# Graph attention, linear mixing, causal attention and a top-2 expert layer

A Trainium2 kernel in raw Bass, and a series of changes to it. Each change is traced through the code, then its result is given.

The kernel runs 625 rows as five tiles of 125 partitions through graph attention, a linear-attention mixer, causal attention with rotary embedding and a routed top-2 expert feed-forward layer. The Vector queue builds one-hot edge tiles in `ring` and the PE multiplies them into counts in banks 0 and 1 of `ps`, with `oh_built` and `oh_used` passing tiles back and forth. The causal attention is software-pipelined over 20 steps `n`, in which transposes, logits and ranks share the eight PSUM banks. Routed rows are scattered by Pool to `xg` in DRAM, processed in blocks of 128, and added into `acc` by accumulating DMAs. Each engine runs its own queue, and explicit semaphore waits carry every order between queues.

## The inputs

The reference program's inputs, by name, type and shape:

~~~text
x: float32 [625, 256]
src: int32 [20000]
dst: int32 [20000]
L0_gnn_Wq: float32 [256, 256]
L0_gnn_bq: float32 [256]
L0_gnn_Wk: float32 [256, 256]
L0_gnn_bk: float32 [256]
L0_gnn_Wv: float32 [256, 256]
L0_gnn_bv: float32 [256]
L0_gnn_Wskip: float32 [256, 256]
L0_gnn_bskip: float32 [256]
L0_gnn_gamma: float32 [256]
L0_gnn_beta_ln: float32 [256]
L0_mix_w_qkv: float32 [1536, 256]
L0_mix_w_out: float32 [256, 512]
L0_mix_b_out: float32 [256]
L0_ffn_ln1_w: float32 [256]
L0_ffn_ln2_w: float32 [256]
L0_ffn_wq: float32 [256, 256]
L0_ffn_wk: float32 [128, 256]
L0_ffn_wv: float32 [128, 256]
L0_ffn_wo: float32 [256, 256]
L0_ffn_router_w: float32 [8, 256]
L0_ffn_w1: float32 [8, 682, 256]
L0_ffn_w2: float32 [8, 256, 682]
L0_ffn_w3: float32 [8, 682, 256]
~~~

## The kernel

This version passes the check below. Parts that the changes do not touch are left out, as marked.

~~~python
import numpy as np
import concourse.bass as bass
from concourse import mybir
from contextlib import ExitStack
fp32 = mybir.dt.float32
bf16 = mybir.dt.bfloat16
fp16 = mybir.dt.float16
i32 = mybir.dt.int32
u32 = mybir.dt.uint32
ALU = mybir.AluOpType
ACT = mybir.ActivationFunctionType
AX = mybir.AxisListType
N, D = 625, 256
NT, TP = 5, 125
KC = D // 128
H, C = 4, 64
EDGES = 20000
ET = EDGES // TP
EG = 5
NG = ET // EG
SLOTS = 4
MH = 8
MI = MH * C
NE, HID = 8, 682
HH = HID // 2
HC = 3
HCW = (128, 128, HH - 256)
MAXB = 17
NB = MAXB + 1
CAP = 640
RW = D + 2
XROWS = NE * CAP + 128
EPS = 1e-5
EPS_RMS = 1e-6
BIG = 1e30
def build(nc, x, edge_groups, edge_src, edge_dst, w_gnn, b_gnn_qk, b_gnn_vs, w_mix_kv, w_mix_q,
          w_mix_out, rows, w_ffn_qkv, w_ffn_o, ln1_col, w_router, w13, w2, c_f32, c_bf16, c_iota,
          c_rope, c_row, c_pad, out):
    xg = nc.dram_tensor("xg_scratch", (XROWS, RW), fp32, kind="Internal").ap()
    acc = nc.dram_tensor("acc_scratch", (N + 128, D), fp32, kind="Internal").ap()
    ctx = ExitStack()
    with ctx:
        def sb(name, shape, dt=fp32):
            return ctx.enter_context(nc.sbuf_tensor(name, shape, dt))
        def sem(name):
            return ctx.enter_context(nc.semaphore(name))
# ... lines 47 to 55 left out
        NLATE = 5
        late_flat = W13[:, NE - NLATE:NE, :, :].rearrange("p e k n -> p (e k n)")
        VS = late_flat[0:TP, 0:2560].rearrange("p (i n) -> p i n", i=NT)
        gqkT = late_flat[:, 2560:5060].rearrange("p (m n) -> p m n", m=4)
        edge_mask = late_flat[:, 5060:6624].bitcast(bf16)[0:TP, 0:3125].rearrange("p (i n) -> p i n", i=NT)
        X = late_flat[0:TP, 6624:7904].rearrange("p (i n) -> p i n", i=NT)
# ... lines 62 to 69 left out
        CM = sb("CM", [128, 4352])
        AT = CM[0:TP, 0:1250].rearrange("p (u j n) -> p u j n", u=2, j=NT)
# ... lines 72 to 81 left out
        NEARLY = 3
        ring = W13[:, 0:NEARLY, :, :].rearrange("p e k n -> p (e k n)")[0:TP, 0:SLOTS * EG * 384].bitcast(fp16)
        ring = ring.rearrange("p (s k n) -> p s k n", s=SLOTS, k=EG)
        QKV_MEM = sb("QKV_MEM", [128, 3140])
        QKT = QKV_MEM[:, 0:1875].rearrange("p (m n) -> p m n", m=3)
# ... lines 87 to 89 left out
        ER = sb("ER", [128, 1888])
        E = ER[0:TP, 0:1875].rearrange("p (s n) -> p s n", s=3)
# ... lines 92 to 139 left out
        blki = sb("blki", [1, 2 * NB + 4], i32)
        slot_w = sb("slot_w", [128, 2])
        slot_id = sb("slot_id", [128, 2], i32)
        ps = ctx.enter_context(nc.psum_tensor("ps", [128, 8, 512], fp32))
        def flat(b, n=1024):
            return ps[:, b:b + (n + 511) // 512, :].rearrange("p b n -> p (b n)")[:, 0:n]
        ld_x, ld_const, ld_edges, ld_gnn, ld_mix, ld_ffn, ld_rows = (
            sem(n) for n in ("ld_x", "ld_const", "ld_edges", "ld_gnn", "ld_mix", "ld_ffn", "ld_rows"))
        ld_w, ld_late, xg_emptied = sem("ld_w"), sem("ld_late"), sem("xg_emptied")
        ld_pad, acc_emptied, acc_stored = sem("ld_pad"), sem("acc_emptied"), sem("acc_stored")
        link_dve, link_pool = sem("link_dve"), sem("link_pool")
        consts_set = sem("consts_set")
        var1, rstd1, xn_done, xnT_ps, xnT_done = (
            sem(n) for n in ("var1", "rstd1", "xn_done", "xnT_ps", "xnT_done"))
# ... lines 154 to 171 left out
        S2_ps, max2_done, exp2_done, ET_ps, ET_done, AV2_done, y_done, O2_used = (
            sem(n) for n in ("S2_ps", "max2_done", "exp2_done", "ET_ps", "ET_done", "AV2_done",
                             "y_done", "O2_used"))
        yT_ps, yT_done, wo_ps, x2_done = (sem(n) for n in ("yT_ps", "yT_done", "wo_ps", "x2_done"))
        ms3, r3, flat_done, flatT_ps, flatT_done, logit_ps = (
            sem(n) for n in ("ms3", "r3", "flat_done", "flatT_ps", "flatT_done", "logit_ps"))
        rmax_done, rexp_done, sel_done, rank_ps, rank_used, blk_done, slot_done = (
            sem(n) for n in ("rmax_done", "rexp_done", "sel_done", "rank_ps", "rank_used", "blk_done",
                             "slot_done"))
        scattered = [sem("scattered0"), sem("scattered1")]
        xblk_ld = [sem("xblk_ld0"), sem("xblk_ld1")]
        y_added, last_y_added, y_free = sem("y_added"), sem("last_y_added"), sem("y_free")
        y_seen = sem("y_seen")
        mxT_ps, mxT_done, ab_ps, silu_done, g_done, gT_ps, gT_copied, y_ps, y_copied = (
            sem(n) for n in ("mxT_ps", "mxT_done", "ab_ps", "silu_done", "g_done", "gT_ps",
                             "gT_copied", "y_ps", "y_copied"))
        res_done, meta_done, out_stored = sem("res_done"), sem("meta_done"), sem("out_stored")
        block = ctx.enter_context(nc.Block())
        MIX_OUT = (9, 11, 13, 15, 17)
        FT_BANK = (5, 5, 7, 0, 2)
        LG_BANK = (5, 5, 1, 1, 3)
        def R(i, a, n):
            return rt[:, 64 * (i + 1) + a:64 * (i + 1) + a + n]
        def sel_of(i):
            return rt[:, 840 + 4 * i:844 + 4 * i].bitcast(bf16)
        HALVES = ((0, 313), (313, 625))
        @block.sync
        def _(sp):
            sp.dma_start(X, x.rearrange("(i p) c -> p i c", p=TP)).then_inc(ld_x, 16)
            sp.dma_start(cf[:, :], c_f32).then_inc(ld_const, 16)
            sp.dma_start(edgesg, edge_groups).then_inc(ld_edges, 16)
            sp.dma_start(crow[:, :], c_row).then_inc(ld_edges, 16)
            sp.dma_start(dsti, edge_dst).then_inc(ld_edges, 16)
            sp.dma_start(srci, edge_src).then_inc(ld_edges, 16)
            sp.dma_start(iota16, c_iota.partition_broadcast(TP)).then_inc(ld_edges, 16)
            sp.dma_start(wgnn, w_gnn).then_inc(ld_gnn, 16)
            sp.dma_start(bqk[:, :], b_gnn_qk).then_inc(ld_gnn, 16)
            sp.dma_start(bvs, b_gnn_vs.partition_broadcast(TP)).then_inc(ld_gnn, 16)
            sp.dma_start(wkv, w_mix_kv).then_inc(ld_mix, 16)
            sp.dma_start(wmq, w_mix_q).then_inc(ld_mix, 16)
            sp.dma_start(wmo, w_mix_out).then_inc(ld_mix, 16)
            sp.dma_start(rowv, rows[0:3, :].partition_broadcast(TP)).then_inc(ld_rows, 16)
            sp.dma_start(ln2, rows[3, :].partition_broadcast(TP)).then_inc(ld_rows, 16)
            sp.dma_start(cbf[:, :], c_bf16).then_inc(ld_const, 16)
            sp.dma_start(rope, c_rope).then_inc(ld_const, 16)
            sp.dma_start(wqkv, w_ffn_qkv).then_inc(ld_ffn, 16)
            sp.dma_start(wo[:, :, :], w_ffn_o).then_inc(ld_ffn, 16)
            sp.dma_start(wr[:, :, :], w_router).then_inc(ld_ffn, 16)
            sp.dma_start(ln1c[:, :], ln1_col).then_inc(ld_ffn, 16)
            for e in range(NEARLY, NE - NLATE):
                sp.dma_start(W13[:, e, :, :], w13[:, e, :, :]).then_inc(ld_w, 16)
            sp.dma_start(pad, c_pad).then_inc(ld_pad, 16)
            sp.wait_ge(ld_pad, 16)
            sp.dma_start(xg.rearrange("(j p) c -> p j c", p=128),
                         pad.unsqueeze(1).to_broadcast([128, XROWS // 128, RW])).then_inc(xg_emptied, 16)
            sp.dma_start(acc[N:N + 128, :], pad[:, 0:D]).then_inc(acc_emptied, 16)
            sp.wait_ge(cnt_ps, NT)
            for e in range(NEARLY):
# ... lines 230 to 238 left out
            sp.wait_ge(xg_emptied, 16)
            sp.wait_ge(acc_emptied, 16)
            sp.wait_ge(var2, 1)
            for e in range(NE - NLATE, NE):
                sp.dma_start(W13[:, e, :, :], w13[:, e, :, :]).then_inc(ld_late, 16)
            for i in range(NT):
                sp.wait_ge(res_done, i + 1)
                sp.dma_start(acc[i * TP:(i + 1) * TP, :], x1[:, i, :]).then_inc(acc_stored, 16)
            def rows_of(s):
                return sp.value_load(blki[0:1, bass.ds(s + NB, 1)], min_val=0, max_val=NE * CAP)
            sp.wait_ge(blk_done, 1)
            iters = sp.value_load(blki[0:1, 2 * NB:2 * NB + 1], min_val=1, max_val=(MAXB - 1) // 2)
            first, second = rows_of(0), rows_of(1)
            sp.wait_ge(scattered[0], 32 * 3)
            sp.wait_ge(scattered[1], 32 * 2)
            sp.dma_start(xblk[:, 0, :], xg[bass.ds(first, 128), :]).then_inc(xblk_ld[0], 16)
            sp.dma_start(xblk[:, 1, :], xg[bass.ds(second, 128), :]).then_inc(xblk_ld[1], 16)
            with sp.Fori(0, iters) as m:
                for u, s in ((0, 2 * m + 1), (1, 2 * m + 2)):
                    row = rows_of(s + 1)
                    sp.wait_ge(mxT_ps, s)
                    sp.wait_ge(meta_done, s)
                    sp.dma_start(xblk[:, u, :], xg[bass.ds(row, 128), :]).then_inc(xblk_ld[u], 16)
            sp.wait_ge(last_y_added, 16)
            sp.dma_start(out, acc[0:N, :]).then_inc(out_stored, 16)
            sp.wait_ge(out_stored, 16)
        @block.gpsimd
        def _(pool):
            steps = [0]
            def link(ins):
                steps[0] += 1
                ins.then_inc(link_pool, 1)
                pool.wait_ge(link_pool, steps[0])
            nc.gpsimd.memset(powm[:, :], -0.5).then_inc(consts_set, 1)
            nc.gpsimd.memset(zero16, 0.0).then_inc(consts_set, 1)
            nc.gpsimd.memset(dbd, 0.0).then_inc(consts_set, 1)
            pool.wait_ge(consts_set, 3)
            pool.wait_ge(var1, 1)
            nc.gpsimd.tensor_tensor(rstd[:, 0:NT], v_eps[:, 0:NT], powm[:, 0:NT], ALU.pow).then_inc(rstd1, 1)
            pool.wait_ge(ld_gnn, 48)
            nc.gpsimd.tensor_scalar(bqk[:, 0:2], bqk[:, 0:2], -1.0 / 8.0, 0.0, ALU.mult, ALU.add).then_inc(bq_scaled, 1)
            pool.wait_ge(wmean_done, 1)
            wk3 = wkv.rearrange("p k (h c) -> p (k h) c", c=C)
            nc.gpsimd.tensor_tensor(wk3, wk3, wmean[:, :].unsqueeze(2).to_broadcast([128, 32, C]),
                                    ALU.subtract).then_inc(wkv_centred, 1)
            for i in range(NT):
                pool.wait_ge(vs_copied, i + 1)
                nc.gpsimd.tensor_tensor(VS[:, i, :], VS[:, i, :], bvs, ALU.add).then_inc(vs_done, 1)
            pool.wait_ge(ld_rows, 32)
            pool.wait_ge(ld_x, 16)
            link(nc.gpsimd.tensor_tensor(beta, beta, bout, ALU.add))
            for i in range(NT):
                nc.gpsimd.tensor_tensor(x1[:, i, :], X[:, i, :], beta, ALU.add).then_inc(xb_done, 1)
            def mask(i):
                pool.wait_ge(cnt_done, 2 * i + 2)
                nc.gpsimd.tensor_scalar(edge_mask[:, i, :], cnt[:, i, :], 0.0, BIG, ALU.is_equal,
                                        ALU.mult).then_inc(mask_done, 1)
            for i in range(NT - 1):
                mask(i)
            pool.wait_ge(sq_done, NT)
            link(nc.gpsimd.tensor_scalar(ss[:, :, :], ss[:, :, :], 1.0 / C, EPS, ALU.mult, ALU.add))
            link(nc.gpsimd.tensor_tensor(ssp[:, :, :], ss[:, :, 0:8], ss[:, :, 8:16], ALU.mult))
# ... lines 301 to 306 left out
            mask(NT - 1)
            pool.wait_ge(varg, 1)
            nc.gpsimd.tensor_tensor(rstd[:, 0:NT], v_eps[:, 0:NT], powm[:, 0:NT], ALU.pow).then_inc(rstdg, 1)
            pool.wait_ge(var2, 1)
            nc.gpsimd.tensor_tensor(rstd[:, :], v_eps[:, :], powm[:, 0:2 * NT], ALU.pow).then_inc(r2, 1)
            def scatter(i):
                pool.wait_ge(slot_done, i + 1)
                pool.wait_ge(xg_emptied, 16)
                for k in range(2):
                    nc.gpsimd.indirect_dma_start(
                        xg, bass.IndirectOffsetOnAxis(rti[:, 40 + 2 * i + k:41 + 2 * i + k], 0),
                        rowbuf[:, i % 2, k, :], None).then_inc(scattered[i % 2], 16)
            for i in range(NT):
                pool.wait_ge(ms3, i + 1)
                nc.gpsimd.tensor_tensor(rstd[:, i:i + 1], v_eps[:, i:i + 1], powm[:, i:i + 1], ALU.pow).then_inc(r3, 1)
                if i:
                    scatter(i - 1)
                if i < NT - 1:
                    nc.gpsimd.tensor_tensor(x1[:, i, :], x1[:, i, :], xn[:, i, :], ALU.add).then_inc(res_done, 1)
            scatter(NT - 1)
            nc.gpsimd.tensor_tensor(x1[:, NT - 1, :], x1[:, NT - 1, :], xn[:, NT - 1, :], ALU.add).then_inc(res_done, 1)
            pool.wait_ge(blk_done, 1)
            iters = pool.value_load(blki[0:1, 2 * NB:2 * NB + 1], min_val=1, max_val=(MAXB - 1) // 2)
            pool.wait_ge(acc_stored, 16 * NT)
            pool.wait_ge(acc_emptied, 16)
            def add_rows(u):
                pool.sem_inc(y_seen, 1)
                return nc.gpsimd.indirect_dma_start(
                    acc, bass.IndirectOffsetOnAxis(slot_id[:, u:u + 1], 0), yb[:, u, :], None,
                    compute_op=ALU.add)
            with pool.Fori(0, iters) as m:
                for u, s in ((0, 2 * m), (1, 2 * m + 1)):
                    pool.wait_ge(y_copied, s + 2)
                    add_rows(u).then_inc(y_added, 16)
                    pool.wait_ge(y_added, 16 * s + 16)
                    pool.sem_inc(y_free, 1)
            pool.wait_ge(y_copied, 2 * iters + 2)
            add_rows(0).then_inc(last_y_added, 16)
        @block.scalar
        def _(act):
# ... lines 347 to 356 left out
            def cnt_copy(b):
                act.wait_ge(cnt_ps, b + 1)
                if b == 0:
                    act.wait_ge(range_done, 1)
                nc.scalar.copy(cnt[:, b, 0:512], ps[0:TP, 0, :]).then_inc(cnt_done, 1)
                nc.scalar.copy(cnt[:, b, 512:N], ps[0:TP, 1, 0:N - 512]).then_inc(cnt_done, 1)
# ... lines 363 to 384 left out
            def gnn_AT(n):
                act.wait_ge(AT_ps, n + 1)
                if n >= 2:
                    act.wait_ge(AV_done, n - 1)
                nc.scalar.copy(AT[:, n % 2, :, :],
                               flat(4)[0:TP, 0:640].rearrange("p (j n) -> p j n", j=NT)[:, :, 0:TP]).then_inc(AT_done, 1)
# ... lines 391 to 414 left out
            def qkT_copy(i):
                act.wait_ge(qkT_ps, i + 1)
                t = ps[:, 4 + i % 2, 0:384].rearrange("p (m n) -> p m n", m=3)[:, :, 0:TP]
                nc.scalar.mul(QKT[:, 0:2, i * TP:(i + 1) * TP], t[:, 0:2, :], 0.125)
                nc.scalar.copy(QKT[:, 2, i * TP:(i + 1) * TP], t[:, 2, :]).then_inc(qkT_done, 1)
# ... lines 420 to 425 left out
            def ffn_ET(n):
                i = n // 4
                act.wait_ge(ET_ps, n + 1)
                if n >= 2:
                    act.wait_ge(AV2_done, n - 1)
                nc.scalar.copy(AT[:, n % 2, 0:i + 1, :],
                               flat(4)[0:TP, 0:640].rearrange("p (j n) -> p j n", j=NT)[:, 0:i + 1, 0:TP]).then_inc(ET_done, 1)
            def ffn_yT(i):
                act.wait_ge(yT_ps, i + 1)
                nc.scalar.copy(yT[:, i % 2, :, :],
                               ps[:, 7, 0:256].rearrange("p (k n) -> p k n", k=KC)[:, :, 0:TP]).then_inc(yT_done, 1)
            def flatT_copy(i):
                act.wait_ge(flatT_ps, i + 1)
                nc.scalar.copy(xnT[:, :, i * TP:(i + 1) * TP],
                               ps[:, FT_BANK[i], 0:256].rearrange("p (k n) -> p k n", k=KC)[:, :, 0:TP]).then_inc(flatT_done, 1)
            def router_exp(i):
                act.wait_ge(rmax_done, i + 1)
                nc.scalar.activation(R(i, 16, 8), R(i, 8, 8), ACT.Exp, bias=R(i, 52, 1),
                                     accum_out=R(i, 53, 1)).then_inc(rexp_done, 1)
            for n in range(20):
                i = n // 4
# ... lines 447 to 469 left out
            def xT_copy(s, u):
                act.wait_ge(mxT_ps, s + 1)
                nc.scalar.copy(xTb[:, u, :, :], ps[:, 7, 0:256].rearrange("p (k n) -> p k n", k=KC)).then_inc(mxT_done, 1)
            def silu(s, j):
                act.wait_ge(ab_ps, 2 * s + j + 1)
                if not isinstance(s, int):
                    act.wait_ge(g_done, 2 * s + j - 1)
                nc.scalar.activation(sl[:, j, :], ps[:, 2 * j, 0:HH], ACT.Silu).then_inc(silu_done, 1)
            def hT_copy(s, j):
                act.wait_ge(gT_ps, 2 * s + j + 1)
                nc.scalar.copy(hTb[:, j, :, :], ps[:, 4 + j, 0:384].rearrange("p (k n) -> p k n", k=HC)).then_inc(gT_copied, 1)
            act.wait_ge(blk_done, 1)
            iters = act.value_load(blki[0:1, 2 * NB:2 * NB + 1], min_val=1, max_val=(MAXB - 1) // 2)
            xT_copy(0, 0)
# ... lines 484 to 496 left out
        def _(pe):
            def two_transposes(bank, rows, src_parts=TP):
                for k in range(KC):
                    ins = nc.tensor.transpose(ps[:, bank, 128 * k:128 * k + src_parts],
                                              rows[:, 128 * k:128 * (k + 1)], ident[0:src_parts, 0:src_parts])
                return ins
            pe.wait_ge(ld_const, 48)
            for i in range(NT):
                pe.wait_ge(xn_done, i + 1)
                if i >= 2:
                    pe.wait_ge(xnT_done, i - 1)
                two_transposes(i % 2, xn[:, i, :]).then_inc(xnT_ps, 1)
            pe.wait_ge(gmm_done, 1)
# ... lines 510 to 512 left out
            ins.then_inc(gmm_ps, 1)
            pe.wait_ge(ld_gnn, 48)
            pe.wait_ge(xnT_done, NT)
            for j in range(8):
                m, (a, b) = j // 2, HALVES[j % 2]
                if j >= 4:
                    pe.wait_ge(qk_done, j - 3)
                for k in range(KC):
                    ins = nc.tensor.matmul(ps[:, 2 + j % 4, 0:b - a], wgnn[:, k, 128 * m:128 * (m + 1)],
                                           xnT[:, k, a:b], start=(k == 0), stop=(k == KC - 1))
                ins.then_inc(qk_ps, 1)
            seq = pe.alloc_register("pe_tiles")
            slot = pe.alloc_register("pe_slot")
            pe.reg_mov(seq, 0)
            pe.reg_mov(slot, 0)
            big, small = ps[:, 0, :], ps[:, 1, 0:N - 512]
            def zeros(start):
                nc.tensor.matmul(big, zero16[:, 0:128], zero16, start=start, stop=not start)
                return nc.tensor.matmul(small, zero16[:, 0:128], zero16[:, 0:N - 512], start=start, stop=not start)
            def count(b):
                first = pe.value_load(rangei[0:1, 0, b:b + 1], min_val=0, max_val=NG - 1)
                last = pe.value_load(rangei[0:1, 1, b:b + 1], min_val=1, max_val=NG)
                if b:
                    pe.wait_ge(cnt_done, 2 * b)
                zeros(True)
                with pe.Fori(first, last):
                    done = pe.snap(seq, min_val=0, max_val=NT * ET)
                    r = ring[:, bass.ds(pe.snap(slot, min_val=0, max_val=SLOTS - 1), 1), :, :].rearrange("p a k n -> p (a k) n")
                    for k in range(EG):
                        pe.wait_ge(oh_built, done + (k + 1))
                        nc.tensor.matmul(big, r[:, k, 640:768], r[:, k, 0:512], start=False, stop=False)
                        nc.tensor.matmul(small, r[:, k, 640:768], r[:, k, 512:N], start=False,
                                         stop=False).then_inc(oh_used, 1)
                    pe.reg_add(seq, seq, EG)
                    pe.reg_add(slot, slot, 1)
                    pe.reg_mod(slot, slot, SLOTS)
                zeros(False).then_inc(cnt_ps, 1)
            def mix_kv(i):
                if i >= 2:
                    pe.wait_ge(sq_done, i - 1)
                for j in range(2):
                    for k in range(KC):
                        ins = nc.tensor.matmul(ps[0:TP, 2 + 2 * (i % 2) + j, :], xnT[:, k, i * TP:(i + 1) * TP],
                                               wkv[:, k, 512 * j:512 * (j + 1)], start=(k == 0), stop=(k == KC - 1))
                ins.then_inc(kv_ps, 1)
# ... lines 558 to 567 left out
            count(1)
            pe.wait_ge(ld_mix, 48)
            pe.wait_ge(wkv_centred, 1)
            pe.wait_ge(qk_done, 8)
# ... lines 572 to 582 left out
            def mix_dots():
                pe.wait_ge(kv_normed, NT)
                for p in range(4):
                    for i in range(NT):
                        ins = nc.tensor.matmul(ps[:, 7, 128 * p:128 * (p + 1)],
                                               kvc[0:TP, i, 512 + 128 * p:512 + 128 * (p + 1)],
                                               kvc[0:TP, i, 128 * p:128 * (p + 1)], start=(i == 0), stop=(i == NT - 1))
                ins.then_inc(dots_ps, 1)
# ... lines 591 to 599 left out
            def mix_M2():
                pe.wait_ge(M1_done, 2)
                for m in range(KC):
                    for p in range(4):
                        ins = nc.tensor.matmul(ps[:, 7, 256 * m:256 * (m + 1)], wmq[:, p, 128 * m:128 * (m + 1)],
                                               M1[:, p, :], start=(p == 0), stop=(p == 3))
                ins.then_inc(M2_ps, 1)
# ... lines 607 to 615 left out
            def gnn_AV(n):
                i, h = n // 4, n % 4
                pe.wait_ge(AT_done, n + 1)
                if h == 0 and i:
                    pe.wait_ge(O_used, i)
                for j in range(NT):
                    ins = nc.tensor.matmul(ps[0:TP, 6, C * h:C * (h + 1)], AT[:, n % 2, j, :],
                                           VS[:, j, C * h:C * (h + 1)], start=(j == 0), stop=(j == NT - 1))
                ins.then_inc(AV_done, 1)
            def gnn_T(n):
                pe.wait_ge(A_done, n + 1)
                if n >= 1:
                    pe.wait_ge(AT_done, n)
                for j in range(NT):
                    ins = nc.tensor.transpose(flat(4)[0:TP, 128 * j:128 * j + TP], E[:, n % 3, TP * j:TP * (j + 1)],
                                              ident[0:TP, 0:TP])
                ins.then_inc(AT_ps, 1)
# ... lines 633 to 653 left out
            gnn_T(18)
            gnn_AV(17)
            gnn_T(19)
            gnn_AV(18)
            gnn_AV(19)
            pe.wait_ge(ld_ffn, 64)
            pe.wait_ge(S_used, 20)
            pe.wait_ge(mix_used, NT)
            for i in range(NT):
                pe.wait_ge(h_done, i + 1)
                if i >= 2:
                    pe.wait_ge(hT_done, i - 1)
                two_transposes(i % 2, hrow[:, i, :]).then_inc(hT_ps, 1)
            def qkT(i):
                pe.wait_ge(qkr_done, i + 1)
                if i >= 2:
                    pe.wait_ge(qkT_done, i - 1)
                for m in range(3):
                    ins = nc.tensor.transpose(ps[:, 4 + i % 2, 128 * m:128 * m + TP], qkr[:, 128 * m:128 * (m + 1)],
                                              ident[0:TP, 0:TP])
                ins.then_inc(qkT_ps, 1)
# ... lines 675 to 689 left out
            def ffn_T(n):
# ... lines 691 to 693 left out
                if n == 16:
                    pe.wait_ge(rank_used, 2)
                for j in range(n // 4 + 1):
                    ins = nc.tensor.transpose(flat(4)[0:TP, 128 * j:128 * j + TP], E[:, n % 3, TP * j:TP * (j + 1)],
                                              ident[0:TP, 0:TP])
                ins.then_inc(ET_ps, 1)
            def ffn_AV(n):
                i, h = n // 4, n % 4
                pe.wait_ge(ET_done, n + 1)
                if h == 0 and i:
                    pe.wait_ge(O2_used, i)
                for j in range(i + 1):
                    ins = nc.tensor.matmul(ps[0:TP, 6, C * h:C * (h + 1)], AT[:, n % 2, j, :],
                                           Vc[:, j, C * (h // 2):C * (h // 2) + C], start=(j == 0), stop=(j == i))
                ins.then_inc(AV2_done, 1)
            def ffn_yT(i):
                pe.wait_ge(y_done, i + 1)
                if i:
                    pe.wait_ge(x2_done, i)
                if i == 3:
                    pe.wait_ge(flatT_done, 3)
                two_transposes(7, yat[:, i % 2, :]).then_inc(yT_ps, 1)
            def ffn_wo(i):
                pe.wait_ge(yT_done, i + 1)
                if i:
                    pe.wait_ge(x2_done, i)
                for k in range(KC):
                    ins = nc.tensor.matmul(ps[0:TP, 7, 256:512], yT[:, i % 2, k, :], wo[:, k, :],
                                           start=(k == 0), stop=(k == KC - 1))
                ins.then_inc(wo_ps, 1)
            def flatT(i):
                pe.wait_ge(flat_done, i + 1)
                two_transposes(FT_BANK[i], rowbuf[:, i % 2, 0, :]).then_inc(flatT_ps, 1)
            def logits(i):
                pe.wait_ge(flatT_done, i + 1)
                if i:
                    pe.wait_ge(rank_used, i)
                for k in range(KC):
                    ins = nc.tensor.matmul(ps[0:TP, LG_BANK[i], 256:256 + NE], xnT[:, k, i * TP:(i + 1) * TP],
                                           wr[:, k, :], start=(k == 0), stop=(k == KC - 1))
                ins.then_inc(logit_ps, 1)
            def rank(i):
                pe.wait_ge(sel_done, i + 1)
                for j in range(i + 1):
                    ins = nc.tensor.matmul(ps[0:TP, LG_BANK[i], 272:272 + NE], tri if j == i else ones, sel_of(j),
                                           start=(j == 0), stop=(j == i))
                if i == NT - 1:
                    for j in range(NT):
                        ins = nc.tensor.matmul(ps[0:TP, LG_BANK[i], 288:288 + NE], ones, sel_of(j), start=(j == 0),
                                               stop=(j == NT - 1))
                ins.then_inc(rank_ps, 1)
            for n in range(20):
                i, h = n // 4, n % 4
# ... lines 747 to 750 left out
                S = flat(2 * (n % 2))[0:TP, :]
# ... lines 752 to 767 left out
                if n >= 2:
                    ffn_T(n - 2)
                if n >= 3:
                    ffn_AV(n - 3)
                if n >= 12 and h == 0:
                    rank(i - 3)
                if h == 3 and 11 <= n < 19:
                    logits(i - 2)
                if n >= 10 and h == 2:
                    flatT(i - 2)
                if n >= 7 and h == 3:
                    ffn_yT(i - 1)
                if n >= 8 and h == 0:
# ... lines 781 to 806 left out
            def gT(s, u):
                for j in range(2):
                    pe.wait_ge(g_done, 2 * s + j + 1)
                    for c in range(HC):
                        ins = nc.tensor.transpose(ps[0:HCW[c], 4 + j, 128 * c:128 * (c + 1)],
                                                  gb[:, u, j, 128 * c:128 * c + HCW[c]], ident)
                    ins.then_inc(gT_ps, 1)
# ... lines 814 to 822 left out
            def expert(s):
                return pe.value_load(blki[0:1, bass.ds(s, 1)], min_val=0, max_val=NE - 1)
            pe.wait_ge(blk_done, 1)
            pe.wait_ge(y_done, NT)
            pe.wait_ge(ET_done, 20)
# ... lines 828 to 855 left out
        def _(dve):
            steps = [0]
            def link(ins):
                steps[0] += 1
                ins.then_inc(link_dve, 1)
                dve.wait_ge(link_dve, steps[0])
            def stats(src):
                for i in range(NT):
                    ins = nc.vector.bn_stats(st[:, i, :], src[:, i, :])
                link(ins)
                for i in range(NT):
                    ins = nc.vector.bn_aggr(mv[:, i, :], st[:, i, :])
                link(ins)
                return nc.vector.tensor_scalar(v_eps[:, 0:NT], mv[:, :, 1], EPS, None, ALU.add)
            dve.wait_ge(ld_x, 16)
            stats(X).then_inc(var1, 1)
            dve.wait_ge(ld_edges, 80)
            nc.vector.tensor_reduce(gmm[:, 0:1], edgesg, AX.X, ALU.min)
            nc.vector.tensor_reduce(gmm[:, 1:2], edgesg, AX.X, ALU.max).then_inc(gmm_done, 1)
            dve.wait_ge(rstd1, 1)
            for i in range(NT):
                nc.vector.tensor_scalar(xn[:, i, :], X[:, i, :], mv[:, i, 0:1], rstd[:, i:i + 1],
                                        ALU.subtract, ALU.mult).then_inc(xn_done, 1)
            nc.vector.tensor_copy(srcf, srci)
            link(nc.vector.tensor_copy(dstf, dsti))
            for b in range(NT):
                ins = nc.vector.tensor_scalar(dstrel[:, b, :], dstf, float(TP * b), None, ALU.subtract)
            link(ins)
            dve.wait_ge(ld_mix, 48)
            link(nc.vector.tensor_reduce(wmean[:, :], wkv.rearrange("p k (h c) -> p (k h) c", c=C), AX.X, ALU.add))
            nc.vector.tensor_scalar(wmean[:, :], wmean[:, :], 1.0 / C, None, ALU.mult).then_inc(wmean_done, 1)
            dve.wait_ge(gmm_ps, 1)
            g = rr[:, 0:2 * NG].rearrange("p (k g) -> p k g", k=2)
            link(nc.vector.tensor_copy(rr[:, 0:2 * NG], ps[0:1, 7, 0:2 * NG]))
            bg = NT * NG
            r1 = rr[:, 80:80 + bg].rearrange("p (b g) -> p b g", b=NT)
            r2_ = rr[:, 280:280 + bg].rearrange("p (b g) -> p b g", b=NT)
# ... lines 893 to 904 left out
            link(nc.vector.tensor_scalar(rr[:, 710:715], rr[:, 700:705], -1.0, float(NG), ALU.mult, ALU.add))
            link(nc.vector.tensor_scalar(rr[:, 710:715], rr[:, 710:715], float(NG - 1), None, ALU.min))
            link(nc.vector.tensor_scalar(rr[:, 715:720], rr[:, 710:715], 1.0, None, ALU.add))
            link(nc.vector.tensor_tensor(rr[:, 715:720], rr[:, 715:720], rr[:, 705:710], ALU.max))
            nc.vector.tensor_copy(rangei[:, :, :].rearrange("p k b -> p (k b)"), rr[:, 710:720]).then_inc(range_done, 1)
            dve.wait_ge(range_done, 1)
            seq = dve.alloc_register("dve_tiles")
            slot = dve.alloc_register("dve_slot")
            dve.reg_mov(seq, 0)
            dve.reg_mov(slot, 0)
            dve.sem_inc(oh_used, SLOTS * EG)
            for b in range(NT):
                first = dve.value_load(rangei[0:1, 0, b:b + 1], min_val=0, max_val=NG - 1)
                last = dve.value_load(rangei[0:1, 1, b:b + 1], min_val=1, max_val=NG)
                with dve.Fori(first, last) as gi:
                    done = dve.snap(seq, min_val=0, max_val=NT * ET)
                    r = ring[:, bass.ds(dve.snap(slot, min_val=0, max_val=SLOTS - 1), 1), :, :].rearrange("p a k n -> p (a k) n")
                    for k in range(EG):
                        dve.wait_ge(oh_used, done + (k + 1))
                        nc.vector.tensor_scalar(r[:, k, 0:N], iota16, srcf[:, bass.ds(EG * gi + k, 1)], None,
                                                ALU.is_equal)
                        nc.vector.tensor_scalar(r[:, k, 640:768], iota16[:, 0:128],
                                                dstrel[:, b, bass.ds(EG * gi + k, 1)], None,
                                                ALU.is_equal).then_inc(oh_built, 1)
                    dve.reg_add(seq, seq, EG)
                    dve.reg_add(slot, slot, 1)
                    dve.reg_mod(slot, slot, SLOTS)
            dve.wait_ge(cnt_done, 2 * NT)
            def mix_dbd():
                dve.wait_ge(dots_ps, 1)
                dve.wait_ge(consts_set, 3)
                for r in (0, 64):
                    ins = nc.vector.tensor_scalar(dbd[r:r + 64, :, r:r + 64],
                                                  ps[r:r + 64, 7, :].rearrange("p (e n) -> p e n", e=4)[:, :, r:r + 64],
                                                  1.0 / N, None, ALU.mult)
                ins.then_inc(dbd_done, 1)
            def mix_add(i):
                dve.wait_ge(mix_ps, i + 1)
                dve.wait_ge(xb_done, i + 1)
                nc.vector.tensor_tensor(x1[:, i, :], ps[0:TP, 7, 0:256], x1[:, i, :], ALU.add).then_inc(mix_used, 1)
            def gnn_weigh(n):
                dve.wait_ge(exp_done, n + 1)
                nc.vector.tensor_tensor_reduce(out=E[:, n % 3, :], in0=E[:, n % 3, :], in1=cnt[:, n // 4, :], scale=1.0,
                                               scalar=0.0, op0=ALU.mult, op1=ALU.add,
                                               accum_out=den[:, n:n + 1]).then_inc(A_done, 1)
            def gnn_out(i):
# ... lines 951 to 954 left out
                nc.vector.tensor_tensor(hrow[:, i, :].rearrange("p (h c) -> p h c", c=C),
                                        ps[0:TP, 6, 0:256].rearrange("p (h c) -> p h c", c=C),
                                        rd[:, :].unsqueeze(2).to_broadcast([TP, H, C]), ALU.mult).then_inc(O_used, 1)
                dve.wait_ge(O_used, i + 1)
                nc.vector.tensor_tensor(VS[:, i, D:512], VS[:, i, D:512], hrow[:, i, :], ALU.add).then_inc(agg_done, 1)
# ... lines 960 to 993 left out
            dve.wait_ge(r2, 1)
            for i in range(NT):
                nc.vector.tensor_scalar(hrow[:, i, :], x1[:, i, :], mv[:, i, 0:1], rstd[:, NT + i:NT + i + 1],
                                        ALU.subtract, ALU.mult).then_inc(h_done, 1)
            for i in range(NT):
                nc.vector.tensor_scalar(xn[:, i, :], x1[:, i, :], mv[:, i, 0:1], rstd[:, i:i + 1], ALU.subtract, ALU.mult)
            rot = rt[:, 64:64 + 768].rearrange("p (k n) -> p k n", k=2)
            for i in range(NT):
                dve.wait_ge(qkv_ps, i + 1)
                qk = ps[0:TP, 2 + i % 2, 0:384].rearrange("p (h s c) -> p h s c", h=6, s=2)
                ra = rot[:, 0, :].rearrange("p (h s c) -> p h s c", h=6, s=2)
                rb = rot[:, 1, :].rearrange("p (h s c) -> p h s c", h=6, s=2)
                cos = rope[:, 0, i, :].unsqueeze(1).to_broadcast([TP, 6, C])
# ... lines 1007 to 1018 left out
            def ffn_y(i):
                dve.wait_ge(exp2_done, 4 * i + 4)
                link(nc.vector.reciprocal(rd[:, :], den2[:, 4 * i:4 * i + 4]))
                dve.wait_ge(AV2_done, 4 * i + 4)
                nc.vector.tensor_tensor(yat[:, i % 2, :].rearrange("p (h c) -> p h c", c=C),
                                        ps[0:TP, 6, 0:256].rearrange("p (h c) -> p h c", c=C),
                                        rd[:, :].unsqueeze(2).to_broadcast([TP, H, C]), ALU.mult).then_inc(y_done, 1)
                dve.wait_ge(y_done, i + 1)
                dve.sem_inc(O2_used, 1)
            def ffn_x2(i):
                dve.wait_ge(wo_ps, i + 1)
                nc.vector.tensor_tensor(xn[:, i, :], ps[0:TP, 7, 256:512], xn[:, i, :], ALU.add).then_inc(x2_done, 1)
                dve.wait_ge(x2_done, i + 1)
                link(nc.vector.tensor_tensor_reduce(out=rt[:, 400:656], in0=xn[:, i, :], in1=xn[:, i, :], scale=1.0 / D,
                                                    scalar=0.0, op0=ALU.mult, op1=ALU.add, accum_out=rt[:, 30 + i:31 + i]))
                nc.vector.tensor_scalar(v_eps[:, i:i + 1], rt[:, 30 + i:31 + i], EPS_RMS, None, ALU.add).then_inc(ms3, 1)
            def flat_rows(i):
                if i >= 2:
                    dve.wait_ge(scattered[i % 2], 32 * (i // 2))
                dve.wait_ge(r3, i + 1)
                for k in range(2):
                    ins = nc.vector.scalar_tensor_tensor(out=rowbuf[:, i % 2, k, 0:D], in0=xn[:, i, :],
                                                         scalar=rstd[:, i:i + 1], in1=ln2, op0=ALU.mult, op1=ALU.mult)
                    if k == 0:
                        ins.then_inc(flat_done, 1)
                nc.vector.tensor_copy(rowbuf[:, i % 2, :, D + 1:D + 2],
                                      ids[:, i:i + 1].unsqueeze(1).to_broadcast([TP, 2, 1]))
            def top2(i):
                dve.wait_ge(logit_ps, i + 1)
                link(nc.vector.tensor_copy(R(i, 0, 8), ps[0:TP, LG_BANK[i], 256:256 + NE]))
                link(nc.vector.max(out=R(i, 8, 8), in_=R(i, 0, 8)))
                nc.vector.tensor_scalar(R(i, 52, 1), R(i, 8, 1), -1.0, None, ALU.mult).then_inc(rmax_done, 1)
                link(nc.vector.max_index(out=rti[:, 8 * i:8 * i + 8], in_max=R(i, 8, 8), in_values=R(i, 0, 8)))
                link(nc.vector.tensor_copy(R(i, 24, 2), rti[:, 8 * i:8 * i + 2]))
                oh = R(i, 32, 16).rearrange("p (k e) -> p k e", k=2)
                link(nc.vector.tensor_tensor(oh, iota8.unsqueeze(1).to_broadcast([TP, 2, NE]),
                                             R(i, 24, 2).unsqueeze(2).to_broadcast([TP, 2, NE]), ALU.is_equal))
                nc.vector.tensor_tensor(sel_of(i), oh[:, 0, :], oh[:, 1, :], ALU.add).then_inc(sel_done, 1)
            def slots(i):
                dve.wait_ge(rexp_done, i + 1)
                link(nc.vector.tensor_scalar(R(i, 26, 1), R(i, 53, 1), 1e-9, 1.0, ALU.mult, ALU.add))
                link(nc.vector.tensor_tensor(R(i, 26, 1), R(i, 26, 1), R(i, 17, 1), ALU.add))
                link(nc.vector.reciprocal(R(i, 27, 1), R(i, 26, 1)))
                nc.vector.tensor_copy(rowbuf[:, i % 2, 0, D:D + 1], R(i, 27, 1))
                nc.vector.tensor_tensor(rowbuf[:, i % 2, 1, D:D + 1], R(i, 27, 1), R(i, 17, 1), ALU.mult)
                dve.wait_ge(rank_ps, i + 1)
                oh = R(i, 32, 16).rearrange("p (k e) -> p k e", k=2)
                nc.vector.tensor_tensor(R(i, 54, 8), ps[0:TP, LG_BANK[i], 272:272 + NE], region, ALU.add).then_inc(rank_used, 1)
                dve.wait_ge(rank_used, i + 1)
                link(nc.vector.tensor_tensor(oh, oh, R(i, 54, 8).unsqueeze(1).to_broadcast([TP, 2, NE]), ALU.mult))
                link(nc.vector.tensor_reduce(R(i, 28, 2), oh, AX.X, ALU.add))
                nc.vector.tensor_copy(rti[:, 40 + 2 * i:42 + 2 * i], R(i, 28, 2)).then_inc(slot_done, 1)
            for n in range(20):
                i = n // 4
# ... lines 1073 to 1120 left out
            def gate(s, u, j):
                dve.wait_ge(silu_done, 2 * s + j + 1)
                nc.vector.tensor_tensor(gb[:, u, j, :], ps[:, 2 * j + 1, 0:HH], sl[:, j, :], ALU.mult).then_inc(g_done, 1)
# ... lines 1124 to 1126 left out
            def y_copy(s, u):
                dve.wait_ge(y_ps, s + 1)
                dve.wait_ge(y_free, s + 1)
                nc.vector.tensor_scalar(yb[:, u, :], ps[:, 6, 0:D], slot_w[:, u:u + 1], None,
                                        ALU.mult).then_inc(y_copied, 1)
            def meta(u, s):
                dve.wait_ge(y_free, s + 1)
                dve.wait_ge(xblk_ld[u], s // 2 * 16 + 16 if isinstance(s, int) else 16 * m + 16 + 16 * (1 - u))
                nc.vector.tensor_copy(slot_w[:, u:u + 1], xblk[:, u, D:D + 1])
                nc.vector.tensor_copy(slot_id[:, u:u + 1], xblk[:, u, D + 1:D + 2]).then_inc(meta_done, 1)
# ... lines 1137 to 1147 left out
    def cols(w):
        n, k = w.shape
        return w.T.reshape(k // 128, 128, n).transpose(1, 0, 2)
    def krows(w):
        k, n = w.shape
        return w.reshape(k // 128, 128, n).transpose(1, 0, 2)
# ... lines 1154 to 1213 left out
def kernel(**inputs):
# ... lines 1215 to 1218 left out
    args = [nc.dram_tensor(k, v.shape, mybir.dt.from_np(v.dtype), kind="ExternalInput").ap() for k, v in arrays.items()]
    args.append(nc.dram_tensor("out", (N, D), fp32, kind="ExternalOutput").ap())
# ... lines 1221 to 1224 left out
~~~

## The check

Each version is built for the chip and then run in the instruction-level simulator with its race detector on. The run must end, and the outputs must be finite and agree with the reference within bounds. A version can fail by a data race (a PSUM bank conflict among them), a semaphore race, a deadlock, NaN or inf, wrong values, a read of memory that it has not written, or a refusal by the build. The simulator fills memory that was never written with NaN and refuses most reads of bytes that still belong to an earlier tile.

## Change 1, to the kernel above

This one passes the check and is taken as given; a later change starts from it.

~~~diff
--- before.py
+++ after.py
@@ -143,8 +143,8 @@
         ps = ctx.enter_context(nc.psum_tensor("ps", [128, 8, 512], fp32))
         def flat(b, n=1024):
             return ps[:, b:b + (n + 511) // 512, :].rearrange("p b n -> p (b n)")[:, 0:n]
-        ld_x, ld_const, ld_edges, ld_gnn, ld_mix, ld_ffn, ld_rows = (
-            sem(n) for n in ("ld_x", "ld_const", "ld_edges", "ld_gnn", "ld_mix", "ld_ffn", "ld_rows"))
+        ld_x, ld_ident, ld_groups, ld_const, ld_edges, ld_gnn, ld_mix, ld_ffn, ld_rows = (
+            sem(n) for n in ("ld_x", "ld_ident", "ld_groups", "ld_const", "ld_edges", "ld_gnn", "ld_mix", "ld_ffn", "ld_rows"))
         ld_w, ld_late, xg_emptied = sem("ld_w"), sem("ld_late"), sem("xg_emptied")
         ld_pad, acc_emptied, acc_stored = sem("ld_pad"), sem("acc_emptied"), sem("acc_stored")
         link_dve, link_pool = sem("link_dve"), sem("link_pool")
~~~

## Change 2, to the kernel above

~~~diff
--- before.py
+++ after.py
@@ -327,10 +327,9 @@
             nc.gpsimd.tensor_tensor(x1[:, NT - 1, :], x1[:, NT - 1, :], xn[:, NT - 1, :], ALU.add).then_inc(res_done, 1)
             pool.wait_ge(blk_done, 1)
             iters = pool.value_load(blki[0:1, 2 * NB:2 * NB + 1], min_val=1, max_val=(MAXB - 1) // 2)
-            pool.wait_ge(acc_stored, 16 * NT)
-            pool.wait_ge(acc_emptied, 16)
             def add_rows(u):
-                pool.sem_inc(y_seen, 1)
+                pool.wait_ge(acc_stored, 16 * NT)
+                pool.wait_ge(acc_emptied, 16)
                 return nc.gpsimd.indirect_dma_start(
                     acc, bass.IndirectOffsetOnAxis(slot_id[:, u:u + 1], 0), yb[:, u, :], None,
                     compute_op=ALU.add)
~~~

The change moves the Pool queue's waits for `acc_stored` and `acc_emptied` into `add_rows`, where each call repeats them, and drops the increment of `y_seen`. Two things are to be checked: whether both waits are satisfied before every accumulating DMA into `acc`, on each pass of the loop and after it, and whether no instruction waits for a count of `y_seen`.

SP's five stores to `acc[i * TP:(i + 1) * TP, :]` each add 16 to `acc_stored`, so `16 * NT` = 80 needs all five complete. The one store to `acc[N:N + 128, :]` takes `acc_emptied` to 16. `add_rows` now tests both counts directly before its `indirect_dma_start`, in both calls of each loop pass and in the call after the loop. The five `res_done` increments that release the stores stand on Pool ahead of these waits, so the counts arrive. They only rise, so every later call passes at once. Between the old place and the first call there is only the wait for `y_copied`, and no access to `acc`.

What follows an accumulate is counted by other semaphores. Pool waits for `y_added` at `16 * s + 16` and then increments `y_free`. The Vector functions `y_copy` and `meta` wait for `y_free` before rewriting `yb` and `slot_id`. SP waits for `last_y_added` at 16 before reading `acc`. No printed line waits for `y_seen`, and these orders stand without it.

Verdict: it passes the check.

Result: the version passed the check.

## Change 3, to the kernel above

~~~diff
--- before.py
+++ after.py
@@ -912,7 +912,7 @@
             slot = dve.alloc_register("dve_slot")
             dve.reg_mov(seq, 0)
             dve.reg_mov(slot, 0)
-            dve.sem_inc(oh_used, SLOTS * EG)
+            dve.sem_inc(oh_used, SLOTS)
             for b in range(NT):
                 first = dve.value_load(rangei[0:1, 0, b:b + 1], min_val=0, max_val=NG - 1)
                 last = dve.value_load(rangei[0:1, 1, b:b + 1], min_val=1, max_val=NG)
~~~

The change lowers the credit that the Vector queue gives itself on `oh_used` before the one-hot loop from `SLOTS * EG` to `SLOTS`. Two things are to be checked: whether `count` returns `oh_used` often enough for the builder to reach every `oh_built` count the PE waits for, and whether each part of `ring` is rebuilt only after the PE's matmuls have read it.

Number the tiles from 0. The builder's `dve.wait_ge(oh_used, done + (k + 1))` needs t + 1 for tile t, and `count` waits for `oh_built` at t + 1 and then adds one to `oh_used`. Both queues step `seq` by `EG` and loop over the same `rangei` values, so they number tiles alike. A credit of 4 admits tiles 0 to 3. A later tile t needs t - 3 tiles used, and those tiles, up to t - 4, are already built, so the PE can consume them and bring `oh_used` to 4 + (t - 3) = t + 1. After its loop the Vector queue waits for `cnt_done` at `2 * NT`, which needs every count anyway, so the shorter lead delays no other signal it owes.

`ring` holds 4 * 5 = 20 tiles, so tile t reuses the place of tile t - 20. By then every tile through t - 4 has been read. The increment sits on the `small` matmul, and matmuls complete in program order (the Trainium skill, "TensorE: Matmul & The Clock Gate"), so it covers `big` too.

Verdict: it passes the check.

Result: the version passed the check.

## Change 4, on top of change 1

~~~diff
--- before.py
+++ after.py
@@ -16,9 +16,9 @@
 H, C = 4, 64
 EDGES = 20000
 ET = EDGES // TP
-EG = 5
+EG = 8
 NG = ET // EG
-SLOTS = 4
+SLOTS = 2
 MH = 8
 MI = MH * C
 NE, HID = 8, 682
@@ -198,9 +198,9 @@
         @block.sync
         def _(sp):
             sp.dma_start(X, x.rearrange("(i p) c -> p i c", p=TP)).then_inc(ld_x, 16)
-            sp.dma_start(cf[:, :], c_f32).then_inc(ld_const, 16)
-            sp.dma_start(edgesg, edge_groups).then_inc(ld_edges, 16)
-            sp.dma_start(crow[:, :], c_row).then_inc(ld_edges, 16)
+            sp.dma_start(cf[:, :], c_f32).then_inc(ld_ident, 16)
+            sp.dma_start(edgesg, edge_groups).then_inc(ld_groups, 16)
+            sp.dma_start(crow[:, :], c_row).then_inc(ld_groups, 16)
             sp.dma_start(dsti, edge_dst).then_inc(ld_edges, 16)
             sp.dma_start(srci, edge_src).then_inc(ld_edges, 16)
             sp.dma_start(iota16, c_iota.partition_broadcast(TP)).then_inc(ld_edges, 16)
@@ -500,7 +500,7 @@
                     ins = nc.tensor.transpose(ps[:, bank, 128 * k:128 * k + src_parts],
                                               rows[:, 128 * k:128 * (k + 1)], ident[0:src_parts, 0:src_parts])
                 return ins
-            pe.wait_ge(ld_const, 48)
+            pe.wait_ge(ld_ident, 16)
             for i in range(NT):
                 pe.wait_ge(xn_done, i + 1)
                 if i >= 2:
@@ -657,6 +657,7 @@
             gnn_AV(18)
             gnn_AV(19)
             pe.wait_ge(ld_ffn, 64)
+            pe.wait_ge(ld_const, 32)
             pe.wait_ge(S_used, 20)
             pe.wait_ge(mix_used, NT)
             for i in range(NT):
@@ -869,21 +870,13 @@
                 return nc.vector.tensor_scalar(v_eps[:, 0:NT], mv[:, :, 1], EPS, None, ALU.add)
             dve.wait_ge(ld_x, 16)
             stats(X).then_inc(var1, 1)
-            dve.wait_ge(ld_edges, 80)
+            dve.wait_ge(ld_groups, 32)
             nc.vector.tensor_reduce(gmm[:, 0:1], edgesg, AX.X, ALU.min)
             nc.vector.tensor_reduce(gmm[:, 1:2], edgesg, AX.X, ALU.max).then_inc(gmm_done, 1)
             dve.wait_ge(rstd1, 1)
             for i in range(NT):
                 nc.vector.tensor_scalar(xn[:, i, :], X[:, i, :], mv[:, i, 0:1], rstd[:, i:i + 1],
                                         ALU.subtract, ALU.mult).then_inc(xn_done, 1)
-            nc.vector.tensor_copy(srcf, srci)
-            link(nc.vector.tensor_copy(dstf, dsti))
-            for b in range(NT):
-                ins = nc.vector.tensor_scalar(dstrel[:, b, :], dstf, float(TP * b), None, ALU.subtract)
-            link(ins)
-            dve.wait_ge(ld_mix, 48)
-            link(nc.vector.tensor_reduce(wmean[:, :], wkv.rearrange("p k (h c) -> p (k h) c", c=C), AX.X, ALU.add))
-            nc.vector.tensor_scalar(wmean[:, :], wmean[:, :], 1.0 / C, None, ALU.mult).then_inc(wmean_done, 1)
             dve.wait_ge(gmm_ps, 1)
             g = rr[:, 0:2 * NG].rearrange("p (k g) -> p k g", k=2)
             link(nc.vector.tensor_copy(rr[:, 0:2 * NG], ps[0:1, 7, 0:2 * NG]))
@@ -908,27 +901,38 @@
             link(nc.vector.tensor_tensor(rr[:, 715:720], rr[:, 715:720], rr[:, 705:710], ALU.max))
             nc.vector.tensor_copy(rangei[:, :, :].rearrange("p k b -> p (k b)"), rr[:, 710:720]).then_inc(range_done, 1)
             dve.wait_ge(range_done, 1)
-            seq = dve.alloc_register("dve_tiles")
+            dve.wait_ge(ld_edges, 48)
+            nc.vector.tensor_copy(srcf, srci)
+            link(nc.vector.tensor_copy(dstf, dsti))
+            for b in range(NT):
+                ins = nc.vector.tensor_scalar(dstrel[:, b, :], dstf, float(TP * b), None, ALU.subtract)
+            link(ins)
+            seq = dve.alloc_register("dve_groups")
             slot = dve.alloc_register("dve_slot")
             dve.reg_mov(seq, 0)
             dve.reg_mov(slot, 0)
-            dve.sem_inc(oh_used, SLOTS * EG)
+            dve.sem_inc(oh_used, SLOTS)
             for b in range(NT):
                 first = dve.value_load(rangei[0:1, 0, b:b + 1], min_val=0, max_val=NG - 1)
                 last = dve.value_load(rangei[0:1, 1, b:b + 1], min_val=1, max_val=NG)
                 with dve.Fori(first, last) as gi:
-                    done = dve.snap(seq, min_val=0, max_val=NT * ET)
+                    done = dve.snap(seq, min_val=0, max_val=NT * NG)
                     r = ring[:, bass.ds(dve.snap(slot, min_val=0, max_val=SLOTS - 1), 1), :, :].rearrange("p a k n -> p (a k) n")
+                    dve.wait_ge(oh_used, done + 1)
+                    nc.vector.tensor_tensor(r[:, :, 640:768], iota16[:, 0:128].unsqueeze(1).to_broadcast([TP, EG, 128]),
+                                            dstrel[:, b, bass.ds(EG * gi, EG)].unsqueeze(2).to_broadcast([TP, EG, 128]),
+                                            ALU.is_equal)
                     for k in range(EG):
-                        dve.wait_ge(oh_used, done + (k + 1))
-                        nc.vector.tensor_scalar(r[:, k, 0:N], iota16, srcf[:, bass.ds(EG * gi + k, 1)], None,
-                                                ALU.is_equal)
-                        nc.vector.tensor_scalar(r[:, k, 640:768], iota16[:, 0:128],
-                                                dstrel[:, b, bass.ds(EG * gi + k, 1)], None,
-                                                ALU.is_equal).then_inc(oh_built, 1)
-                    dve.reg_add(seq, seq, EG)
+                        ins = nc.vector.tensor_scalar(r[:, k, 0:N], iota16, srcf[:, bass.ds(EG * gi + k, 1)], None,
+                                                      ALU.is_equal)
+                    ins.then_inc(oh_built, 1)
+                    dve.reg_add(seq, seq, 1)
                     dve.reg_add(slot, slot, 1)
                     dve.reg_mod(slot, slot, SLOTS)
+                if b == 0:
+                    dve.wait_ge(ld_mix, 48)
+                    link(nc.vector.tensor_reduce(wmean[:, :], wkv.rearrange("p k (h c) -> p (k h) c", c=C), AX.X, ALU.add))
+                    nc.vector.tensor_scalar(wmean[:, :], wmean[:, :], 1.0 / C, None, ALU.mult).then_inc(wmean_done, 1)
             dve.wait_ge(cnt_done, 2 * NT)
             def mix_dbd():
                 dve.wait_ge(dots_ps, 1)
@@ -997,6 +1001,7 @@
                                         ALU.subtract, ALU.mult).then_inc(h_done, 1)
             for i in range(NT):
                 nc.vector.tensor_scalar(xn[:, i, :], x1[:, i, :], mv[:, i, 0:1], rstd[:, i:i + 1], ALU.subtract, ALU.mult)
+            dve.wait_ge(ld_const, 32)
             rot = rt[:, 64:64 + 768].rearrange("p (k n) -> p k n", k=2)
             for i in range(NT):
                 dve.wait_ge(qkv_ps, i + 1)
~~~

The change regroups the edges, makes the Vector queue build and signal one-hots per group, splits the constant and edge loads over more semaphores, and moves the `wmean` work. Two things are to be checked: whether the waits for `oh_built` and increments of `oh_used` in `count` match the builder's counting, and whether every wait for `ld_const` and `ld_edges` matches the loads still signalling them.

`EG` is now 8 and `SLOTS` is 2. The builder signals `oh_built` once per group, waits for `oh_used` at `done + 1`, and steps `seq` by 1. The diff leaves `count` alone: each of its eight tiles waits for `oh_built` at `done + (k + 1)` and increments `oh_used`. The credit of 2 lets groups 0 and 1 fill slots 0 and 1. Tile 0 of group 0 passes at `oh_built` 1 and raises `oh_used` to 3. Group 2 waits for exactly 3, and its slot is 2 mod 2 = 0. Tile 1 of group 0 passes at `oh_built` 2, given by group 1, so its `big` matmul reads slot 0 while group 2's `tensor_scalar` rewrites it.

The PE would also end up waiting for eight counts per group where one is given, but the overwrite comes first, in the first group.

The printed load waits match. `cf` gives `ld_ident` 16, `edgesg` and `crow` give `ld_groups` 32, three loads give `ld_edges` 48, and `cbf` and `rope` give `ld_const` 32. The unordered use of `ring` decides.

Verdict: it fails with a data race.

Result: the version failed with a data race.

~~~text
RaceCondition: Single-core race (core 0)
READ(W13) without proper synchronization with prior op WRITE(W13) which is DVE instruction #59, but this READ is only synchronized with DVE instructions through #56.
Prior Instruction I-3532 : DVE TensorScalarPtr out=[dt.float16@W13_set:R[DVE_tmp_3530][[43648, 125], [1, 625]]] in=[dt.float16@ER_set+2880:[[3776, 125], [1, 625]], dt.float32@ER_set:R[DVE_tmp_3537][[1888, 125], [1, 1]]] op0=AluOpType.is_equal reverse0=False op1=AluOpType.bypass reverse1=False apply_transpose=False is_tensor_scalar_addr=False is_scalar_tensor_tensor=False is_tensor_tensor_scan=False negate_second_output=False 
[cut]
~~~
